# A change to a kernel

A Trainium2 kernel in Tile for eight cores. Each change is traced through the code before it is run; then its result is given, and at the end why.

## The inputs

From the reference program:

~~~python
kernel_name = 'mk_sandwich_d1_jaxref_r8_a16a4b'
~~~

The reference program's inputs, by name, type and shape, before any split over the cores:

~~~text
L0_attn_x: bfloat16 [4, 1024, 128]
L0_attn_ln_g: bfloat16 [128]
L0_attn_ln_b: bfloat16 [128]
L0_attn_w_qkv: bfloat16 [128, 384]
L0_attn_b_qkv: bfloat16 [384]
L0_attn_w_rel: bfloat16 [8, 16]
L0_attn_w_out: bfloat16 [128, 128]
L0_attn_b_out: bfloat16 [128]
L0_ffn_gate_weight: bfloat16 [64, 128]
L0_ffn_e_bias: bfloat16 [64]
L0_ffn_w1: bfloat16 [64, 64, 128]
L0_ffn_w2: bfloat16 [64, 128, 64]
L0_ffn_w3: bfloat16 [64, 64, 128]
L0_ffn_shared_gate: bfloat16 [128, 128]
L0_ffn_shared_up: bfloat16 [128, 128]
L0_ffn_shared_down: bfloat16 [128, 128]
~~~

## The kernel

This version passes the check below. Parts that the changes do not touch are left out, as marked.

~~~python
import contextlib
import math
import numpy as np
import ml_dtypes
import concourse.bass as bass
import concourse.tile as tile
from concourse import mybir
BF = mybir.dt.bfloat16
F32 = mybir.dt.float32
I32 = mybir.dt.int32
ACTF = mybir.ActivationFunctionType
ALU = mybir.AluOpType
AX = mybir.AxisListType
ALL = ("core_a", "core_b", "hbm")
NCORE, NB, T, D, H, HD = 8, 4, 1024, 128, 16, 8
E, NG, CAP = 64, 8, 128
EPS = 1e-5
SCALE = HD ** -0.5
NBF = ml_dtypes.bfloat16
KVW = 256 + 144
# ... lines 21 to 27 left out
def _tables():
# ... lines 29 to 32 left out
    PT = np.zeros((128, T), np.float32)
    for f in range(4):
        for k, (a, b) in enumerate(((sin[:, f], -cos[:, f]), (cos[:, f], sin[:, f]))):
            r = 2 * f + k
            for base, v in ((0, a), (16, b)):
                hi = v.astype(NBF).astype(np.float64)
                PT[base + r] = hi
                PT[base + 8 + r] = v - hi
        PT[66 + 2 * f] = cos[:, f]
        PT[67 + 2 * f] = sin[:, f]
    PT[32] = PT[64] = PT[65] = 1.0
# ... lines 44 to 48 left out
    for r in range(32):
        mk[r, 2 * ((r % 8) // 2) + (r // 16)] = 1.0
    cst = np.concatenate([ident, U, dm, dm, mk], 1).astype(NBF)
    cm = np.zeros((8, 8, 128), np.float32)
    for c in range(8):
        cm[c, :c] = 1.0
    return cst, PT.astype(NBF), cm.reshape(8, 1024).astype(NBF)
def kernel(tc: tile.TileContext, ins: dict, outs: list) -> None:
    nc = tc.nc
    V, A, G, TE = nc.vector, nc.scalar, nc.gpsimd, nc.tensor
    out = outs[0]
    I = {k.replace("L0_attn_", "a_").replace("L0_ffn_", "f_"): v for k, v in ins.items()}
    cst_n, pt_n, cm_n = _tables()
    cst_d = nc.inline_tensor(cst_n, name="c_cst")
    pt_d = nc.inline_tensor(pt_n, name="c_pt")
    cm_d = nc.inline_tensor(cm_n, name="c_cm")
    wscr = [nc.dram_tensor(f"wscr{b}", [E, 128], BF) for b in range(NB)]
    groups = [list(range(8))]
    PS = bass.MemoryType.PSUM
# ... lines 68 to 76 stand in the diff
        m_p = st.enter_context(tc.tile_pool(name="mps", bufs=1, space=PS))
        h_p = st.enter_context(tc.tile_pool(name="hps", bufs=1, space=PS))
        def misc(shape, dt, name):
            return m_p.tile(shape, dt, name=name, tag="misc")
        P = p_p.tile([128, 512], F32, name="P")
        sd = cp.tile([128, NB], F32, name="sd")
        e2 = cp.tile([128, 1], F32, name="e2")
        x_own = cp.tile([128, NB, D], BF, name="x_own")
        wqkv = cp.tile([128, 3 * D], BF, name="wqkv")
        cst = cp.tile([128, cst_n.shape[1]], BF, name="cst")
        ident, U, mkb = cst[:, 0:128], cst[:, 128:256], cst[0:32, 512:520]
        dmk = cst[:, 256:512].rearrange("p (s c) -> p s c", s=2)
        PT = cp.tile([128, 128], BF, name="PT")
        gl = cp.tile([128, 1], BF, name="gl")
        lb = cp.tile([128, 33], BF, name="lb")
        bqr = cp.tile([33, 384], BF, name="bqr")
        wr4 = cp.tile([32, H], BF, name="wr4")
        cm = cp.tile([1, 8, 128], BF, name="cm")
        w1o = cp.tile([128, 4, D], BF, name="w1o")
        w3o = cp.tile([128, 4, D], BF, name="w3o")
        w2o = cp.tile([128, 8, 64], BF, name="w2o")
        wout = cp.tile([128, D], BF, name="wout")
        bout = cp.tile([1, D], BF, name="bout")
        shl = cp.tile([128, 3, D], BF, name="shl")
# ... lines 101 to 116 stand in the diff
            cc.wait_inc(cc.sems[sem], inc, acquire=[dst])
        V.memset(e2[:], EPS * EPS)
# ... lines 119 to 124 stand in the diff
        A.activation(out=junk[:, 0:1], in_=e2[:], func=ACTF.Sqrt)
        V.memset(lb[:], 0.0)
# ... lines 127 to 145 stand in the diff
        mv0 = cp.tile([128, NB, 2], F32, name="mv0")
        r0 = cp.tile([128, NB], F32, name="r0")
        z = cp.tile([128, NB, D], BF, name="z")
        zT = cp.tile([128, NB * 128], BF, name="zT")
        def ln_a(bs):
            for b in bs:
                V.bn_stats(out=stt[:, b, :], in_=x_own[:, b, :])
            for b in bs:
                V.bn_aggr(out=mv0[:, b, :], in_=stt[:, b, :])
            c = slice(bs[0], bs[-1] + 1)
            A.activation(out=sd[:, c], in_=mv0[:, c, 1], func=ACTF.Sqrt, scale=1.0 + EPS, bias=e2[:])
        def ln_b(bs):
            c = slice(bs[0], bs[-1] + 1)
            V.reciprocal(out=r0[:, c], in_=sd[:, c])
            for b in bs:
                V.tensor_scalar(out=z[:, b, :], in0=x_own[:, b, :], scalar1=mv0[:, b, 0:1], scalar2=r0[:, b:b + 1], op0=ALU.subtract, op1=ALU.mult)
        ln_a([0])
        ln_a([1, 2, 3])
        A.activation(out=junk[:, 1:2], in_=sd[:, 3:4], func=ACTF.Exp)
        ln_b([0])
        zps = misc([128, 128], BF, "zps0")
        TE.transpose(zps[:], z[:, 0, :], ident)
        gf = cp.tile([128, 2], F32, name="gf")
        V.tensor_copy(out=gf[:, 0:1], in_=gl[:])
        V.tensor_scalar(out=gf[:, 1:2], in0=gl[:], scalar1=SCALE, scalar2=None, op0=ALU.mult)
        V.tensor_scalar(out=wgk[:, :, 0:64], in0=wqkv[:, D:2 * D].rearrange("p (s c) -> p s c", s=2), scalar1=gf[:, 0:1], scalar2=None, op0=ALU.mult)
        V.tensor_scalar(out=wg_v[:], in0=wqkv[:, 2 * D:3 * D], scalar1=gf[:, 0:1], scalar2=None, op0=ALU.mult)
        V.tensor_copy(out=zT[:, 0:128], in_=zps[:])
        def HDIAG(t, r, s):
            return t[r, :, :].rearrange("p h c -> p (h c)")[:, 1024 * s:1024 * s + 1088].rearrange("p (h c) -> p h c", c=136)[:, :, 0:8]
# ... lines 176 to 184 stand in the diff
                        in1=mkb.unsqueeze(1).to_broadcast([32, H, 8]), op=ALU.mult)
        def kv_mm(b, lane):
            t = h_p.tile([128, 512], F32, name=f"kv{b}", tag=lane)
            zt = zT[:, b * 128:(b + 1) * 128]
            for s in range(2):
                TE.matmul(t[:, s * 128:(s + 1) * 128], lhsT=wgk[:, s, :], rhs=zt, start=True, stop=False)
                TE.matmul(t[:, s * 128:(s + 1) * 128], lhsT=dmk[:, s, :], rhs=PT[:], start=False, stop=True)
            TE.matmul(t[:, 256:384], lhsT=zt, rhs=wg_v[:], start=True, stop=True)
            return t
        def kv_ev(b, t, eng):
            V.tensor_copy(out=kvo[b][:, 0:256], in_=t[:, 0:256])
            o = kvo[b][:, 256:KVW].rearrange("p (h e) -> p h e", e=9)[:, :, 0:8]
            i = t[:, 256:384].rearrange("p (h e) -> p h e", e=8)
            if eng is A:
# ... lines 199 to 209 stand in the diff
                TE.matmul(o, lhsT=rj[:, 4 * c + j, :], rhs=PT[:], start=False, stop=True)
            return t
        def q_ev(b, c, t, eng):
            o = qm[b][:, 4 * c:4 * c + 4, :].rearrange("p j q -> p (j q)")
            if eng is A:
# ... lines 215 to 223 stand in the diff
                        (bout, I["a_b_out"].rearrange("(o p) -> o p", o=1)), (gwl, I["f_gate_weight"][:, :]),
                        (ebb, I["f_e_bias"].rearrange("(o e) -> o e", o=1).partition_broadcast(128))):
            nc.sync.dma_start(out=t_[:], in_=src)
        for k, nm in enumerate(("gate", "up", "down")):
            nc.sync.dma_start(out=shl[:, k, :], in_=I["f_shared_" + nm][:, :])
        nc.sync.dma_start(out=cm[:], in_=cm_d[bass.ds(pid, 1), :].rearrange("o (r q) -> o r q", r=8))
        shT = cp.tile([128, 2, D], BF, name="shT")
        sdT = cp.tile([128, D], BF, name="sdT")
        gwT = cp.tile([128, E], BF, name="gwT")
        obh = cp.tile([1, D], BF, name="obh")
# ... lines 234 to 242 stand in the diff
            def __init__(self, gen, pen):
# ... lines 244 to 254 stand in the diff
            return dict(eng=eng if isinstance(eng, dict) else {eng: ns}, deps=deps, acq=acq, rel=rel, pen=pen)
        def run():
            while True:
                best = None
                for t in tasks:
                    r = t.req
                    if r is None:
                        continue
# ... lines 263 to 290 stand in the diff
            gather(dst, src, sem)
            free["DMA"] = max(free["DMA"], free["Pool"] + 1300) + nbytes / 360
            ev[key] = free["DMA"] + 900
        def g_lnrest():
            yield R("DVE", 88)
            V.reciprocal(out=r0[:, 1:4], in_=sd[:, 1:4])
            for b in range(1, NB):
                t = yield R("DVE", 223)
                V.tensor_scalar(out=z[:, b, :], in0=x_own[:, b, :], scalar1=mv0[:, b, 0:1], scalar2=r0[:, b:b + 1], op0=ALU.subtract, op1=ALU.mult)
            yield R("PE", 200, acq="misc")
# ... lines 301 to 335 stand in the diff
            TE.transpose(tp[:, 384:448], gwl[:], ident[0:64, 0:64])
            yield R("DVE", 331)
# ... lines 338 to 357 stand in the diff
            V.tensor_copy(out=obh[:], in_=obf[:])
            t, _ = yield R("DVE", 130)
            V.tensor_tensor(out=obl[:], in0=obf[:], in1=obh[:], op=ALU.subtract)
            ev["ob"] = t
        def wt(kind, pair):
            r, t = divmod(pair, 4)
            return wta[kind][:, r, t * D:(t + 1) * D]
        total = 16 * NB
        s_t, p_t = {}, {}
        prog = {"ex": -1, "up": 0}
        def g_qk():
# ... lines 369 to 381 stand in the diff
                r, _ = yield R("ACT", 904, deps=deps)
                p = pp.tile([128, 2, 4, 128], BF, name=f"p{n}", tag="p")
                A.activation(out=p[:].rearrange("p i j q -> p (i j q)"), in_=s_t.pop(n)[:].rearrange("p i c -> p (i c)"), func=ACTF.Exp)
                p_t[n] = p
                prog["ex"] = n
                ev[("ex", n)] = r
        def g_pv():
# ... lines 389 to 395 stand in the diff
                p = p_t.pop(n)
# ... lines 397 to 403 stand in the diff
                    spawn(g_fin(b), 100)
        trow = {}
        x2s, yTs, wbs, hms = {}, {}, {}, {}
        def dve(ns=80, **k):
            return R("DVE", ns, **k)
        def g_rstd(var, name, box):
            t = wp.tile([128, 6], F32, name=name, tag="rs")
            v, a, y, t0, w1, t1 = (t[:, i:i + 1] for i in range(6))
            yield dve()
            V.tensor_scalar(out=v, in0=var, scalar1=EPS, scalar2=256.0, op0=ALU.add, op1=ALU.mult)
            yield dve()
            V.tensor_scalar(out=a.bitcast(I32), in0=v.bitcast(I32), scalar1=1, scalar2=None, op0=ALU.logical_shift_right)
            yield dve()
            V.tensor_scalar(out=y.bitcast(I32), in0=a.bitcast(I32), scalar1=-1.0, scalar2=float(0x5F3759DF), op0=ALU.mult, op1=ALU.add)
            yield dve()
            V.scalar_tensor_tensor(out=t0, in0=v, scalar=y, in1=y, op0=ALU.mult, op1=ALU.mult)
            yield dve()
            V.scalar_tensor_tensor(out=w1, in0=t0, scalar=-3.0, in1=y, op0=ALU.add, op1=ALU.mult)
            yield dve()
            V.scalar_tensor_tensor(out=t1, in0=v, scalar=w1, in1=w1, op0=ALU.mult, op1=ALU.mult)
            yield dve()
            r = wp.tile([128, 1], F32, name=name + "r", tag="rr")
            V.scalar_tensor_tensor(out=r[:], in0=t1, scalar=-12.0, in1=w1, op0=ALU.add, op1=ALU.mult)
            box.append(r)
        def g_stats(src, name, box):
            s6 = wp.tile([128, 6], F32, name=f"s6{name}", tag="s6")
            mv = wp.tile([128, 2], F32, name=f"mv{name}", tag="mv")
            yield dve(202)
            V.bn_stats(out=s6[:], in_=src)
            yield dve()
            V.bn_aggr(out=mv[:], in_=s6[:])
            box.append(mv)
            yield from g_rstd(mv[:, 1:2], name, box)
        def g_fin(b):
            o3 = P[:, 0:144].rearrange("p (h e) -> p h e", e=9)
            rec = wp.tile([128, H], F32, name="rec")
            yield dve(deps=[("pv", 16 * b + 15)])
            V.reciprocal(out=rec[:], in_=o3[:, :, 8])
            at = wp.tile([128, H, HD], BF, name="at")
            yield dve(200)
            V.tensor_tensor(out=at[:], in0=o3[:, :, 0:8], in1=rec[:].unsqueeze(2).to_broadcast([128, H, HD]), op=ALU.mult)
            if b + 1 < NB:
                r, _ = yield dve(200)
                V.memset(P[:, 0:144], 0.0)
                ev[("at", b)] = r
# ... lines 449 to 455 stand in the diff
            op = misc([128, D], F32, "op")
            TE.matmul(op[:], lhsT=aT[:], rhs=wout[:], start=True, stop=False)
            TE.matmul(op[:], lhsT=ones[0:1, 0:128], rhs=obh[:], start=False, stop=False)
            TE.matmul(op[:], lhsT=ones[0:1, 0:128], rhs=obl[:], start=False, stop=True)
            box = []
# ... lines 461 to 467 stand in the diff
            x2s[b] = x2
            box = []
            yield from g_stats(x2[:], f"b{b}", box)
            mv, r = box
            y = wp.tile([128, D], F32, name="y")
            yh = wp.tile([128, 2, D], BF, name="yh")
            yield dve(200)
            V.tensor_scalar(out=y[:], in0=x2[:], scalar1=mv[:, 0:1], scalar2=r[:], op0=ALU.subtract, op1=ALU.mult)
            yield dve(130)
            V.tensor_copy(out=yh[:, 0, :], in_=y[:])
            yield dve(200)
            V.tensor_tensor(out=yh[:, 1, :], in0=y[:], in1=yh[:, 0, :], op=ALU.subtract)
            yield R("PE", 140, acq="misc")
# ... lines 481 to 487 stand in the diff
            ev[("yT", b)] = r
            yield R("PE", 100, acq="misc", deps=("gwT",))
# ... lines 490 to 496 stand in the diff
            V.tensor_scalar(out=sc[:], in0=sc[:], scalar1=0.5, scalar2=0.5, op0=ALU.mult, op1=ALU.add)
            sf = wp.tile([128, E], F32, name="sf")
            yield dve(130)
            V.tensor_tensor(out=sf[:], in0=sc[:], in1=ebb[:], op=ALU.add)
            t8 = wp.tile([128, NG, 8], F32, name="t8")
            yield dve(560)
            for g in range(NG):
                V.max(out=t8[:, g, :], in_=sf[:, 8 * g:8 * g + 8])
            gs = wp.tile([128, 2, NG], F32, name="gs")
            yield dve()
            V.tensor_tensor(out=gs[:, 0, :], in0=t8[:, :, 0], in1=t8[:, :, 1], op=ALU.add)
            yield dve()
            V.max(out=gs[:, 1, :], in_=gs[:, 0, :])
            gm = wp.tile([128, NG], F32, name="gm")
            yield dve()
            V.tensor_scalar(out=gm[:], in0=gs[:, 0, :], scalar1=gs[:, 1, 3:4], scalar2=None, op0=ALU.is_ge)
            tm = wp.tile([128, E], F32, name="tm")
            yield dve(130)
            V.tensor_tensor(out=tm[:].rearrange("p (g e) -> p g e", g=NG), in0=sf[:].rearrange("p (g e) -> p g e", g=NG),
                            in1=gm[:].unsqueeze(2).to_broadcast([128, NG, 8]), op=ALU.mult)
            k8 = wp.tile([128, 8], F32, name="k8")
            yield dve(130)
            V.max(out=k8[:], in_=tm[:])
            rp = wp.tile([128, E], F32, name="rp")
            yield dve(130)
            V.match_replace(out=rp[:], in_to_replace=k8[:], in_values=tm[:], imm_value=-1e30)
            M = wp.tile([128, E], BF, name="M")
            yield dve(130)
            V.tensor_tensor(out=M[:], in0=rp[:], in1=tm[:], op=ALU.not_equal)
# ... lines 526 to 532 stand in the diff
            wsum = wp.tile([128, 2], F32, name="wsum")
            yield dve(130)
            V.tensor_tensor(out=w[:], in0=sc[:], in1=M[:], op=ALU.mult)
            yield dve(130)
            V.tensor_reduce(out=wsum[:, 0:1], in_=w[:], axis=AX.X, op=ALU.add)
            yield dve()
            V.tensor_scalar(out=wsum[:, 0:1], in0=wsum[:, 0:1], scalar1=1e-20, scalar2=None, op0=ALU.add)
            yield dve()
            V.reciprocal(out=wsum[:, 1:2], in_=wsum[:, 0:1])
            yield dve(130)
            V.tensor_scalar(out=w[:], in0=w[:], scalar1=wsum[:, 1:2], scalar2=1.25, op0=ALU.mult, op1=ALU.mult)
            yield R("PE", 380, acq="misc", deps=[("cn", b)] + ([("trow", b)] if b else []))
            po = misc([128, E], F32, "po")
            TE.matmul(po[:], lhsT=U, rhs=M[:], start=True, stop=False)
            if b > 0:
                TE.matmul(po[:], lhsT=ones[0:1, 0:128], rhs=trow[b][:], start=False, stop=False)
# ... lines 549 to 565 stand in the diff
            wbs[b] = wb
# ... lines 567 to 579 stand in the diff
        chunks = [(b, c) for b in range(NB) for c in range(17)]
        wchunks = [(b, c) for b in range(NB) for c in range(16)]
        downs = {b: 0 for b in range(NB)}
        def want(n):
            t = 0
            for b in range(NB):
                lo, hi = (16 * (b + 1) + 7, 16 * (b + 2) + 7) if b < 2 else (16 * (b + 1) + 7, 64)
                t += 17 * min(max((n - lo) / (hi - lo), 0), 1)
            return t
        def pace():
            return -700 if prog["ex"] >= 63 or want(prog["ex"]) > prog["up"] else 400
        def acc_of(b):
            c = 144 if b % 2 == 0 else 272
            return P[:, c:c + 128]
        def down_done(b):
            downs[b] += 1
            if downs[b] == 17:
                spawn(g_out(b), 100)
        def g_up(lane):
# ... lines 599 to 608 stand in the diff
                    TE.matmul(hp[:, 0:128], lhsT=shT[:, 0, :], rhs=yb, start=True, stop=True)
                    TE.matmul(hp[:, 256:384], lhsT=shT[:, 1, :], rhs=yb, start=True, stop=True)
                else:
# ... lines 612 to 628 stand in the diff
            down_done(b)
        def g_w(lane):
            while wchunks:
                b, c = wchunks.pop(0)
                r, e = yield R({"Pool": 620, "DVE": 200} if b == 3 else {"Pool": 620}, 0, deps=[("hm", b, c), ("wb", b)], pen=300)
                hw = mp.tile([128, 256], BF, name="hw", tag=lane)
                ENG[e].tensor_tensor(out=hw[:], in0=hms[b][:, 2 * c:2 * c + 2, :].rearrange("p a t -> p (a t)"),
                                     in1=wbs[b][:, 2 * c:2 * c + 2, :].rearrange("p a t -> p (a t)"), op=ALU.mult)
                yield R("PE", 132, deps=[("accfree", b), ("wta", 2)], pen=300)
                for i in range(2):
                    TE.matmul(acc_of(b), lhsT=hw[:, 128 * i:128 * i + 128], rhs=wt(2, 2 * c + i), start=False, stop=False, skip_group_check=True)
                down_done(b)
        def g_out(b):
            box = []
            acc = acc_of(b)
            yield from g_stats(acc, f"c{b}", box)
            mv, r = box
            f = wp.tile([128, D], F32, name="f")
            yield dve(223)
            V.tensor_scalar(out=f[:], in0=acc, scalar1=mv[:, 0:1], scalar2=r[:], op0=ALU.subtract, op1=ALU.mult)
            if b + 2 < NB:
                t, _ = yield dve(200)
                V.memset(acc, 0.0)
                ev[("accfree", b + 2)] = t
            yield dve(200)
            V.tensor_tensor(out=fio[b][:], in0=f[:], in1=x2s[b][:], op=ALU.add)
            yield from g_gather(("fi", b), fia[b][:], fio[b][:], 8 + b, 128 * 8 * 256)
            yield R("SP", 60, deps=[("fi", b)])
            nc.sync.dma_start(out=out[b].rearrange("(r p) d -> p r d", p=128), in_=fia[b][:])
        ev[("accfree", 0)] = ev[("accfree", 1)] = 0
        spawn(g_qk(), 0)
        spawn(g_ex(), 0)
# ... lines 661 to 675 stand in the diff
            spawn(g_w(f"w{i}"), 300)
        run()
~~~

## The check

Each version is built for the chip and then run in the instruction-level simulator with its race detector on. The run must end, and the outputs must be finite and agree with the reference within bounds. A version can fail by a data race, a semaphore race, a deadlock, NaN or inf, wrong values, a read of memory that it has not written, or a refusal by the build. The simulator fills memory that was never written with NaN and refuses most reads of bytes that still belong to an earlier tile. Tile gives a tile its slot at its first write; tiles of one tag take their slots in the order in which the code first writes them, while other ready work may be reordered; a deadlock over slots is found when the kernel is built. The race detector takes semaphore waits and drains, with what follows from them, as order. Queue order serves between TensorE's matmuls and transposes, except in the row-tile case below; on another engine it does not order a compute instruction's write after an earlier compute instruction's read, whatever the distance. It also counts as data races, when nothing orders them, two engines on one PSUM bank and 32-partition quadrant, reads included; two matmuls from different row tiles of one tiling mode into one bank and quadrant; and two Pool instructions in which different Q7 cores both read or both write the same 16 partitions, the cores being counted from each operand's start partition. A wait on an engine's compute instruction covers its earlier compute instructions. Most reads of SBUF or PSUM bytes last written under another tensor's name are refused, padding included.

## Change 1, to the kernel above

~~~diff
--- before.py
+++ after.py
@@ -68,9 +68,9 @@
     ET = mybir.EngineType
     with contextlib.ExitStack() as st:
         cp = st.enter_context(tc.tile_pool(name="cp", bufs=1))
-        wp = st.enter_context(tc.tile_pool(name="wp", bufs=2))
+        wp = st.enter_context(tc.tile_pool(name="wp", bufs=3))
         pp = st.enter_context(tc.tile_pool(name="pp", bufs=4))
-        mp = st.enter_context(tc.tile_pool(name="mp", bufs=3))
+        mp = st.enter_context(tc.tile_pool(name="mp", bufs=2))
         bp = st.enter_context(tc.tile_pool(name="bp", bufs=1))
         s_p = st.enter_context(tc.tile_pool(name="sps", bufs=2, space=PS))
         p_p = st.enter_context(tc.tile_pool(name="pps", bufs=1, space=PS))
@@ -101,16 +101,19 @@
         gwl = cp.tile([E, D], BF, name="gwl")
         ebb = cp.tile([128, E], BF, name="ebb")
         kvo = [cp.tile([128, KVW], BF, name=f"kvo{b}") for b in range(NB)]
-        kva = [cp.tile([128, 8, KVW], BF, name=f"kva{b}") for b in range(NB)]
+        kva = [cp.tile([128, 8, KVW], BF, name=f"kva{b}") if b else None for b in range(NB)]
         wto = cp.tile([128, 12, D], BF, name="wto")
         wta = [cp.tile([128, 8, 4 * D], BF, name=f"wta{k}") for k in range(3)]
+        ko0 = cp.tile([128, 256], BF, name="ko0")
+        ka0 = cp.tile([128, 8, 256], BF, name="ka0")
+        va0 = cp.tile([128, 8, 144], BF, name="va0")
         cno = [cp.tile([128, E], BF, name=f"cno{b}") for b in range(NB)]
         cna = [cp.tile([128, 8, E], BF, name=f"cna{b}") for b in range(NB)]
         fio = [cp.tile([128, D], BF, name=f"fio{b}") for b in range(NB)]
         fia = [cp.tile([128, 8, D], BF, name=f"fia{b}") for b in range(NB)]
         qm = [cp.tile([128, H, 128], BF, name=f"qm{b}") for b in range(NB)]
-        shared = [t[:] for t in kva] + [t[:] for t in wta] + [t[:] for t in cna] + [t[:] for t in fia]
-        cc = st.enter_context(tc.collective(replica_groups=groups, shared_outs=shared, sems=15))
+        shared = [ka0[:], va0[:]] + [t[:] for t in kva[1:]] + [t[:] for t in wta] + [t[:] for t in cna] + [t[:] for t in fia]
+        cc = st.enter_context(tc.collective(replica_groups=groups, shared_outs=shared, sems=16))
         st.enter_context(tc.manual_schedule(engines={ET.PE, ET.Activation, ET.DVE, ET.Pool}))
         def gather(dst, src, sem):
             inc = cc.remote_dma_broadcast_einops(dst, src, remote_sem=cc.sems[sem], repeat="R p c -> S p R c")
@@ -119,6 +122,8 @@
         nc.sync.dma_start(out=x_own[:], in_=I["a_x"].rearrange("b p d -> p b d"))
         pid = nc.sync.partition_id()
         nc.sync.dma_start(out=wqkv[:], in_=I["a_w_qkv"][:, :])
+        for i in range(4):
+            (nc.gpsimd if i else nc.sync).dma_start(out=wr4[8 * i:8 * i + 8, :], in_=I["a_w_rel"][:, :])
         nc.sync.dma_start(out=PT[:], in_=pt_d[:, bass.ds(pid * 128, 128)])
         nc.sync.dma_start(out=bqr[32:33, :], in_=I["a_b_qkv"].rearrange("(o c) -> o c", o=1))
         junk = cp.tile([128, 2], F32, name="junk")
@@ -127,19 +132,18 @@
         nc.scalar.dma_start(out=cst[:], in_=cst_d[:, :])
         nc.scalar.dma_start(out=gl[:], in_=I["a_ln_g"].rearrange("(p o) -> p o", o=1))
         nc.scalar.dma_start(out=lb[:, 32:33], in_=I["a_ln_b"].rearrange("(p o) -> p o", o=1))
-        for i in range(4):
-            nc.sync.dma_start(out=wr4[8 * i:8 * i + 8, :], in_=I["a_w_rel"][:, :])
         wqm = cp.tile([128, H + 1, 128], BF, name="wqm")
         rj = cp.tile([128, H + 1, 128], BF, name="rj")
         wgk = cp.tile([128, 2, 128], BF, name="wgk")
         wg_v = cp.tile([128, D], BF, name="wg_v")
         ones = cp.tile([128, 144], BF, name="ones")
         zer = cp.tile([128, 400], BF, name="zer")
+        V.memset(wgk[:], 0.0)
         V.memset(wqm[:], 0.0)
-        V.memset(wgk[:], 0.0)
+        G.memset(kvo[0][:, 256:KVW], 1.0)
         G.memset(rj[:], 0.0)
         G.memset(ones[:], 1.0)
-        for b in range(NB):
+        for b in range(1, NB):
             G.memset(kvo[b][:, 256:KVW], 1.0)
         G.memset(zer[:], 0.0)
         stt = cp.tile([128, NB, 6], F32, name="st0")
@@ -176,9 +180,9 @@
         br = P[0:33, 0:256]
         TE.matmul(br, lhsT=lb[:], rhs=wqkv[:, 0:2 * D], start=True, stop=False)
         TE.matmul(br, lhsT=ident[32:33, 0:33], rhs=bqr[32:33, 0:2 * D], start=False, stop=True)
-        A.activation(out=dmk[32:33, :, 0:64], in_=P[32:33, 128:256].rearrange("p (s c) -> p s c", s=2), func=ACTF.Copy)
+        V.tensor_copy(out=dmk[32:33, :, 0:64], in_=P[32:33, 128:256].rearrange("p (s c) -> p s c", s=2))
         for s in range(2):
-            A.activation(out=HDIAG(rj, slice(32, 33), s), in_=P[32:33, 64 * s:64 * s + 64].rearrange("p (j d) -> p j d", d=8), func=ACTF.Copy, scale=SCALE)
+            V.tensor_scalar(out=HDIAG(rj, slice(32, 33), s), in0=P[32:33, 64 * s:64 * s + 64].rearrange("p (j d) -> p j d", d=8), scalar1=SCALE, scalar2=None, op0=ALU.mult)
         for s in range(2):
             V.tensor_scalar(out=HDIAG(wqm, slice(0, 128), s), in0=wqkv[:, 64 * s:64 * s + 64].rearrange("p (j d) -> p j d", d=8), scalar1=gf[:, 1:2], scalar2=None, op0=ALU.mult)
         G.tensor_tensor(out=rj[0:32, 0:H, 66:74], in0=wr4[:].unsqueeze(2).to_broadcast([32, H, 8]),
@@ -199,11 +203,22 @@
                 A.activation(out=o, in_=i, func=ACTF.Copy)
             else:
                 V.tensor_copy(out=o, in_=i)
-        t = kv_mm(0, "hA")
-        kv_ev(0, t, A)
-        gather(kva[0][:], kvo[0][:], 0)
+        tk = h_p.tile([128, 256], F32, name="k0", tag="hA")
+        tv = h_p.tile([128, 128], F32, name="v0", tag="hB")
+        for s in range(2):
+            TE.matmul(tk[:, s * 128:(s + 1) * 128], lhsT=wgk[:, s, :], rhs=zT[:, 0:128], start=True, stop=False)
+            TE.matmul(tk[:, s * 128:(s + 1) * 128], lhsT=dmk[:, s, :], rhs=PT[:], start=False, stop=True)
+        V.tensor_copy(out=ko0[:], in_=tk[:])
+        gather(ka0[:], ko0[:], 0)
+        TE.matmul(tv[:], lhsT=zT[:, 0:128], rhs=wg_v[:], start=True, stop=True)
+        A.activation(out=kvo[0][:, 256:KVW].rearrange("p (h e) -> p h e", e=9)[:, :, 0:8], in_=tv[:].rearrange("p (h e) -> p h e", e=8), func=ACTF.Copy)
+        gather(va0[:], kvo[0][:, 256:KVW], 15)
+        def lane_tile(lane, name, dt=F32):
+            if lane[0] == "h":
+                return h_p.tile([128, 512], dt, name=name, tag=lane)
+            return s_p.tile([128, 512], dt, name=name, tag="s")
         def q_mm(b, c, lane):
-            t = h_p.tile([128, 512], F32, name=f"q{b}_{c}", tag=lane)
+            t = lane_tile(lane, f"q{b}_{c}")
             for j in range(4):
                 o = t[:, j * 128:(j + 1) * 128]
                 TE.matmul(o, lhsT=wqm[:, 4 * c + j, :], rhs=zT[:, b * 128:(b + 1) * 128], start=True, stop=False)
@@ -215,9 +230,6 @@
                 A.activation(out=o, in_=t[:], func=ACTF.Copy)
             else:
                 V.tensor_copy(out=o, in_=t[:])
-        for c in range(4):
-            t = q_mm(0, c, "hB" if c % 2 else "hA")
-            q_ev(0, c, t, V if c % 2 else A)
         for t_, src in ((w1o, I["f_w1"].rearrange("e f h -> (e f) h").rearrange("(t p) h -> p t h", p=128)),
                         (w3o, I["f_w3"].rearrange("e f h -> (e f) h").rearrange("(t p) h -> p t h", p=128)),
                         (w2o, I["f_w2"].rearrange("e h f -> h e f")), (wout, I["a_w_out"][:, :]),
@@ -234,9 +246,9 @@
         obl = cp.tile([1, D], BF, name="obl")
         LAT = {"PE": 230, "ACT": 150, "DVE": 130, "Pool": 180, "SP": 100}
         ENG = {"DVE": V, "Pool": G, "ACT": A}
-        free = {"PE": 12300, "ACT": 11800, "DVE": 12800, "Pool": 9900, "SP": 10000, "DMA": 10000}
-        ev = {("kv", 0): 12300, "start": 0}
-        locks = {"misc": 0, "hA": 0, "hB": 0, "P": 0}
+        free = {"PE": 6000, "ACT": 6400, "DVE": 6400, "Pool": 7200, "SP": 7000, "DMA": 9500}
+        ev = {("kv", 0): 9500, ("v", 0): 10500, "start": 6000, "w": 8500, "rj": 6500}
+        locks = {"misc": 6000, "hA": 6500, "hB": 6500, "SA": 0, "SB": 0}
         holder = {}
         tasks = []
         class Task:
@@ -244,11 +256,15 @@
                 self.gen, self.pen, self.ready, self.req = gen, pen, 0, None
                 self.advance(None)
             def advance(self, v):
+                cur[:] = [self]
                 try:
                     r = self.gen.send(v)
                     self.req = r
                 except StopIteration:
                     self.req = None
+        cur = []
+        def tasks_lane():
+            return cur[0].lane
         def spawn(gen, pen):
             tasks.append(Task(gen, pen))
         def R(eng, ns, deps=(), acq=None, rel=None, pen=None):
@@ -263,28 +279,36 @@
                     if any(d not in ev for d in r["deps"]):
                         continue
                     a = r["acq"]
-                    if a is not None and holder.get(a) not in (None, t):
-                        continue
+                    if a is not None:
+                        a = [q for q in ((a,) if isinstance(a, str) else a) if holder.get(q) is None]
+                        if not a:
+                            continue
+                        a = min(a, key=lambda q: locks[q])
                     at = max([t.ready] + [ev[d] for d in r["deps"]] + ([locks[a]] if a else []))
                     e, st_ = min(((e, max(free[e], at)) for e in r["eng"]), key=lambda q: q[1] + r["eng"][q[0]])
                     pen = r["pen"] if r["pen"] is not None else t.pen
                     pen = pen() if callable(pen) else pen
-                    score = st_ + pen
+                    score = st_ + max(pen - 0.4 * (st_ - at), min(pen, -200))
                     if best is None or score < best[0]:
-                        best = (score, st_, e, t)
+                        best = (score, st_, e, t, a)
                 if best is None:
                     break
-                _, st_, e, t = best
+                _, st_, e, t, a = best
                 r = t.req
-                fin = st_ + r["eng"][e]
+                ns = r["eng"][e]
+                if e == "PE" and st_ < 12500:
+                    ns *= 1.6
+                fin = st_ + ns
                 free[e] = fin
                 t.ready = fin + LAT[e]
-                if r["acq"]:
-                    holder[r["acq"]] = t
+                if a:
+                    holder[a] = t
+                    t.lane = a
                 if r["rel"]:
-                    holder[r["rel"]] = None
-                    locks[r["rel"]] = t.ready
-                t.advance((t.ready, e))
+                    q = t.lane
+                    holder[q] = None
+                    locks[q] = t.ready
+                t.advance((t.ready, a if a else e))
             assert all(t.req is None for t in tasks), [t.req for t in tasks if t.req]
         def g_gather(key, dst, src, sem, nbytes):
             yield R("Pool", 60, pen=-100)
@@ -301,35 +325,34 @@
             zps = misc([128, 384], BF, "zps")
             for b in range(1, NB):
                 TE.transpose(zps[:, (b - 1) * 128:b * 128], z[:, b, :], ident)
-            t, _ = yield R("DVE", 331, rel="misc")
+            t, _ = yield R("DVE", 331, rel=True)
             V.tensor_copy(out=zT[:, 128:512], in_=zps[:])
             ev["zT"] = t
         def g_kv(b):
-            yield R("PE", 350, deps=("zT",), acq="hA")
-            t = kv_mm(b, "hA")
+            yield R("PE", 350, deps=("zT",), acq=("hA", "hB"))
+            t = kv_mm(b, tasks_lane())
             yield R("DVE", 331)
             V.tensor_copy(out=kvo[b][:, 0:256], in_=t[:, 0:256])
-            yield R("DVE", 198, rel="hA")
+            yield R("DVE", 198, rel=True)
             V.tensor_copy(out=kvo[b][:, 256:KVW].rearrange("p (h e) -> p h e", e=9)[:, :, 0:8], in_=t[:, 256:384].rearrange("p (h e) -> p h e", e=8))
             yield from g_gather(("kv", b), kva[b][:], kvo[b][:], b, 128 * 8 * KVW * 2)
-        def g_q(b, lane):
-            for c in range(4):
-                yield R("PE", 540, deps=("zT",), acq=lane)
-                t = q_mm(b, c, lane)
-                r, e = yield R({"DVE": 598, "ACT": 900}, 0, rel=lane)
-                q_ev(b, c, t, ENG[e])
-            ev[("q", b)] = r
+        def g_q(b, c, lanes):
+            yield R("PE", 540, deps=("zT", "rj") if b else ("rj",), acq=lanes, pen=lambda: 0 if not b else (220 + b if prog["ex"] < 16 * b - 8 else -300))
+            t = q_mm(b, c, tasks_lane())
+            r, e = yield R({"DVE": 598, "ACT": 478 if b < 2 else 1500}, 0, rel=True)
+            q_ev(b, c, t, ENG[e])
+            ev[("q", b, c)] = r
         def g_wto(k):
-            yield R("PE", 270, acq="hB", deps=("start",))
-            tp = h_p.tile([128, 512], BF, name="wtp", tag="hB")
+            yield R("PE", 270, acq=("hA", "hB"), deps=("w",))
+            tp = lane_tile(tasks_lane(), "wtp", BF)
             for i in range(4):
                 src = w1o[:, i, :] if k == 0 else w3o[:, i, :] if k == 1 else w2o[:, 2 * i:2 * i + 2, :].rearrange("p e f -> p (e f)")
                 TE.transpose(tp[:, i * 128:(i + 1) * 128], src, ident)
-            yield R("DVE", 598, rel="hB")
+            yield R("DVE", 598, rel=True)
             V.tensor_copy(out=wto[:, 4 * k:4 * k + 4, :], in_=tp[:].rearrange("p (t c) -> p t c", t=4))
             yield from g_gather(("wta", k), wta[k][:], wto[:, 4 * k:4 * k + 4, :].rearrange("p t c -> p (t c)"), 12 + k, 128 * 8 * 1024)
         def g_small():
-            yield R("PE", 250, acq="misc")
+            yield R("PE", 250, acq="misc", deps=("w",))
             tp = misc([128, 512], BF, "wts")
             for k in range(3):
                 TE.transpose(tp[:, k * 128:(k + 1) * 128], shl[:, k, :], ident)
@@ -338,20 +361,20 @@
             V.tensor_copy(out=shT[:], in_=tp[:, 0:256].rearrange("p (t c) -> p t c", t=2))
             yield R("DVE", 198)
             V.tensor_scalar(out=sdT[:], in0=tp[:, 256:384], scalar1=0.5, scalar2=None, op0=ALU.mult)
-            t, _ = yield R("DVE", 131, rel="misc")
+            t, _ = yield R("DVE", 131, rel=True)
             V.tensor_copy(out=gwT[:], in_=tp[:, 384:448])
             ev["gwT"] = t
             yield R("PE", 100, acq="misc")
             bvp = misc([128, 1], F32, "bvp")
             TE.matmul(bvp[:], lhsT=wqkv[:, 2 * D:3 * D], rhs=lb[:, 32:33], start=True, stop=False)
             TE.matmul(bvp[:], lhsT=bqr[32:33, 2 * D:3 * D], rhs=ones[32:33, 0:1], start=False, stop=True)
-            yield R("DVE", 70, rel="misc")
+            yield R("DVE", 70, rel=True)
             bvb = cp.tile([128, 1], BF, name="bvb")
             V.tensor_copy(out=bvb[:], in_=bvp[:])
             yield R("PE", 70, acq="misc")
             obp = misc([1, D], F32, "obp")
             TE.matmul(obp[:], lhsT=bvb[:], rhs=wout[:], start=True, stop=True)
-            yield R("DVE", 200, rel="misc")
+            yield R("DVE", 200, rel=True)
             obf = cp.tile([1, D], F32, name="obf")
             V.tensor_tensor(out=obf[:], in0=obp[:], in1=bout[:], op=ALU.add)
             yield R("DVE", 130)
@@ -369,13 +392,16 @@
             for n in range(total):
                 b, m = divmod(n, 16)
                 kt, s = divmod(m, 2)
-                deps = [("kv", b)] + ([("ex", n - 2)] if n >= 2 else []) + ([("q", b)] if b else [])
+                deps = [("kv", b)] + ([("ex", n - 2)] if n >= 2 else []) + [("q", b, c) for c in range(4)]
                 r, _ = yield R("PE", 530, deps=deps)
                 t = s_p.tile([128, 2, 512], F32, name=f"s{n}", tag="s")
+                holder["SA"] = holder["SB"] = None if n == total - 1 else t
                 for i in range(2):
-                    TE.matmul(t[:, i, :], lhsT=kva[b][:, kt, 128 * s:128 * s + 128], rhs=qm[b][:, 8 * s + 4 * i:8 * s + 4 * i + 4, :], start=True, stop=True)
+                    TE.matmul(t[:, i, :], lhsT=(kva[b] if b else ka0)[:, kt, 128 * s:128 * s + 128], rhs=qm[b][:, 8 * s + 4 * i:8 * s + 4 * i + 4, :], start=True, stop=True)
                 s_t[n] = t
                 ev[("qk", n)] = r
+                if n == total - 1:
+                    locks["SA"], locks["SB"] = r + 1100, r + 1100
         def g_ex():
             for n in range(total):
                 deps = [("qk", n)] + ([("pv", n - 4)] if n >= 4 else [])
@@ -389,7 +415,7 @@
             for n in range(total):
                 b, m = divmod(n, 16)
                 kt, s = divmod(m, 2)
-                deps = [("ex", n)] + ([("at", b - 1)] if b and m == 0 else [])
+                deps = [("ex", n)] + ([("v", 0)] if n == 0 else []) + ([("at", b - 1)] if b and m == 0 else [])
                 r, _ = yield R("PE", 210, deps=deps)
                 if n == 0:
                     TE.matmul(P[:, 0:400], lhsT=zer[:, 0:128], rhs=zer[:, 0:400], start=True, stop=False, skip_group_check=True)
@@ -397,7 +423,7 @@
                 for i in range(2):
                     for j in range(4):
                         h = 4 * (2 * s + i) + j
-                        TE.matmul(P[:, 9 * h:9 * h + 9], lhsT=p[:, i, j, :], rhs=kva[b][:, kt, 256 + 9 * h:265 + 9 * h],
+                        TE.matmul(P[:, 9 * h:9 * h + 9], lhsT=p[:, i, j, :], rhs=kva[b][:, kt, 256 + 9 * h:265 + 9 * h] if b else va0[:, kt, 9 * h:9 * h + 9],
                                   start=False, stop=(kt == 7), skip_group_check=True)
                 ev[("pv", n)] = r
                 if m == 15:
@@ -449,7 +475,7 @@
             yield R("PE", 70, acq="misc")
             atp = misc([128, 128], BF, "atp")
             TE.transpose(atp[:], at[:].rearrange("p h e -> p (h e)"), ident)
-            yield dve(131, rel="misc")
+            yield dve(131, rel=True)
             aT = wp.tile([128, 128], BF, name="aT")
             V.tensor_copy(out=aT[:], in_=atp[:])
             yield R("PE", 220, acq="misc", deps=("ob",))
@@ -461,7 +487,7 @@
             yield from g_stats(op[:], f"a{b}", box)
             mv, r = box
             x2 = cp.tile([128, D], F32, name=f"x2_{b}")
-            yield dve(223, rel="misc")
+            yield dve(223, rel=True)
             V.tensor_scalar(out=x2[:], in0=op[:], scalar1=mv[:, 0:1], scalar2=r[:], op0=ALU.subtract, op1=ALU.mult)
             yield dve(200)
             V.tensor_tensor(out=x2[:], in0=x2[:], in1=x_own[:, b, :], op=ALU.add)
@@ -481,7 +507,7 @@
             yp = misc([128, 256], BF, "yp")
             TE.transpose(yp[:, 0:128], yh[:, 0, :], ident)
             TE.transpose(yp[:, 128:256], yh[:, 1, :], ident)
-            r, _ = yield dve(331, rel="misc")
+            r, _ = yield dve(331, rel=True)
             yT = cp.tile([128, 2, 128], BF, name=f"yT{b}")
             V.tensor_copy(out=yT[:], in_=yp[:].rearrange("p (t c) -> p t c", t=2))
             yTs[b] = yT
@@ -490,7 +516,7 @@
             lg = misc([128, E], F32, "lg")
             TE.matmul(lg[:], lhsT=yT[:, 0, :], rhs=gwT[:], start=True, stop=False)
             TE.matmul(lg[:], lhsT=yT[:, 1, :], rhs=gwT[:], start=False, stop=True)
-            yield R("ACT", 110, rel="misc", pen=-600)
+            yield R("ACT", 110, rel=True, pen=-600)
             sc = wp.tile([128, E], F32, name="sc")
             A.activation(out=sc[:], in_=lg[:], func=ACTF.Tanh, scale=0.5)
             yield dve(100)
@@ -526,7 +552,7 @@
             yield R("PE", 60, acq="misc")
             cn = misc([128, E], F32, "cn")
             TE.matmul(cn[:], lhsT=ones[:, 0:128], rhs=M[:], start=True, stop=True)
-            yield dve(130, rel="misc")
+            yield dve(130, rel=True)
             V.tensor_copy(out=cno[b][:], in_=cn[:])
             yield from g_gather(("cn", b), cna[b][:], cno[b][:], 4 + b, 131072)
             w = wp.tile([128, E], F32, name="w")
@@ -549,17 +575,17 @@
             for r_ in range(8):
                 TE.matmul(po[:], lhsT=cm[0:1, r_, :], rhs=cna[b][0:1, r_, :], start=False, stop=(r_ == 7))
             W = wp.tile([128, E], BF, name="W")
-            yield dve(130, rel="misc")
+            yield dve(130, rel=True)
             V.scalar_tensor_tensor(out=W[:], in0=po[:], scalar=float(CAP), in1=w[:], op0=ALU.is_lt, op1=ALU.mult)
             yield R("PE", 70, acq="misc")
             wtp = misc([E, 128], BF, "wtp2")
             TE.transpose(wtp[:], W[:], ident)
-            yield dve(131, rel="misc")
+            yield dve(131, rel=True)
             wT = wp.tile([E, 128], BF, name="wT")
             V.tensor_copy(out=wT[:], in_=wtp[:])
-            yield R("SP", 60)
+            yield R("SP", 60, deps=[("accfree", b)])
             nc.sync.dma_start(out=wscr[b][:, :], in_=wT[:])
-            wb = bp.tile([128, 32, 128], BF, name=f"wb{b}")
+            wb = bp.tile([128, 32, 128], BF, name=f"wb{b}", tag=f"wb{b % 2}")
             for par in range(2):
                 src = wscr[b][:, :].rearrange("(p two) t -> two p t", two=2)[par:par + 1]
                 nc.sync.dma_start(out=wb[64 * par:64 * par + 64, :, :], in_=src.to_broadcast([64, 32, 128]))
@@ -567,13 +593,13 @@
             ev[("wb", b)] = free["SP"] + 7000
             if b + 1 < NB:
                 tot = wp.tile([1, E], F32, name="tot")
-                yield dve(600, pen=600)
+                yield dve(600, pen=200)
                 V.tensor_reduce(out=tot[:], in_=cna[b][0:1, :, :].rearrange("p r e -> p e r"), axis=AX.X, op=ALU.add)
                 if b > 0:
-                    yield dve(130, pen=600)
+                    yield dve(130, pen=200)
                     V.tensor_tensor(out=tot[:], in0=tot[:], in1=trow[b][:], op=ALU.add)
                 tr = wp.tile([1, E], BF, name="trow")
-                r, _ = yield dve(130, pen=600)
+                r, _ = yield dve(130, pen=200)
                 V.tensor_scalar(out=tr[:], in0=tot[:], scalar1=256.0, scalar2=None, op0=ALU.min)
                 trow[b + 1] = tr
                 ev[("trow", b + 1)] = r
@@ -599,10 +625,9 @@
             while chunks:
                 b, c = chunks.pop(0)
                 n = 128 if c == 16 else 256
-                yield R("PE", n + 10, deps=[("yT", b), ("wta", 0), ("wta", 1)], acq=lane, pen=pace)
-                prog["up"] += 1
+                yield R("PE", n + 10, deps=[("yT", b), ("wta", 0), ("wta", 1)] + ([("accfree", 2)] if b == 3 else []), acq=lane, pen=-100)
                 if b not in hms:
-                    hms[b] = bp.tile([128, 33, 128], BF, name=f"hm{b}")
+                    hms[b] = bp.tile([128, 33, 128], BF, name=f"hm{b}", tag=f"hm{b % 3}")
                 yb = yTs[b][:, 0, :]
                 hp = h_p.tile([128, 512], F32, name=f"h{b}_{c}", tag=lane)
                 if c == 16:
@@ -612,17 +637,45 @@
                     for k in range(2):
                         for i in range(2):
                             TE.matmul(hp[:, 256 * k + 128 * i:256 * k + 128 * i + 128], lhsT=wt(k, 2 * c + i), rhs=yb, start=True, stop=True)
-                yield R("ACT", n + 10, pen=pace)
+                hm = hms[b][:, 2 * c:2 * c + n // 128, :].rearrange("p a t -> p (a t)")
+                yield R("ACT", n + 10, pen=-100)
                 th = mp.tile([128, 256], BF, name="th", tag="th" + lane)
-                A.activation(out=th[:, 0:n], in_=hp[:, 0:n], func=ACTF.Tanh, scale=0.5)
-                yield dve(n + 75, pen=150)
-                u = mp.tile([128, 256], BF, name="u", tag="u" + lane)
-                V.scalar_tensor_tensor(out=u[:, 0:n], in0=th[:, 0:n], scalar=1.0, in1=hp[:, 0:n], op0=ALU.add, op1=ALU.mult)
-                t, _ = yield dve(n + 75, pen=150, rel=lane)
-                V.tensor_tensor(out=hms[b][:, 2 * c:2 * c + n // 128, :].rearrange("p a t -> p (a t)"), in0=u[:, 0:n], in1=hp[:, 256:256 + n], op=ALU.mult)
+                if prog["ex"] < 63:
+                    A.activation(out=th[:, 0:n], in_=hp[:, 0:n], func=ACTF.Tanh, scale=0.5)
+                    yield dve(n + 75, pen=150)
+                    u = mp.tile([128, 256], BF, name="u", tag="u" + lane)
+                    V.scalar_tensor_tensor(out=u[:, 0:n], in0=th[:, 0:n], scalar=1.0, in1=hp[:, 0:n], op0=ALU.add, op1=ALU.mult)
+                    t, _ = yield dve(n + 75, pen=150, rel=True)
+                    V.tensor_tensor(out=hm, in0=u[:, 0:n], in1=hp[:, 256:256 + n], op=ALU.mult)
+                else:
+                    A.activation(out=th[:, 0:n], in_=hp[:, 0:n], func=ACTF.Silu)
+                    t, _ = yield dve(n + 75, pen=150, rel=True)
+                    V.scalar_tensor_tensor(out=hm, in0=th[:, 0:n], scalar=2.0, in1=hp[:, 256:256 + n], op0=ALU.mult, op1=ALU.mult)
                 ev[("hm", b, c)] = t
                 if c == 16:
                     spawn(g_sdown(b), 300)
+        def g_up4(lane):
+            while len(chunks) > 2:
+                if chunks[0][1] >= 15:
+                    return
+                (b, c), _ = chunks.pop(0), chunks.pop(0)
+                yield R("PE", 530, deps=[("yT", b), ("wta", 0), ("wta", 1), ("ex", 63)], acq=lane, pen=-100)
+                if b not in hms:
+                    hms[b] = bp.tile([128, 33, 128], BF, name=f"hm{b}", tag=f"hm{b % 3}")
+                hp = s_p.tile([128, 2, 512], F32, name=f"H{b}_{c}", tag="s")
+                for k in range(2):
+                    for i in range(4):
+                        TE.matmul(hp[:, k, 128 * i:128 * i + 128], lhsT=wt(k, 2 * c + i), rhs=yTs[b][:, 0, :], start=True, stop=True)
+                yield R("ACT", 490, pen=-100)
+                th = mp.tile([128, 512], BF, name="th4", tag="th4" + lane)
+                A.activation(out=th[:], in_=hp[:, 0, :], func=ACTF.Silu)
+                t, _ = yield dve(600, pen=150, rel=True)
+                V.scalar_tensor_tensor(out=hms[b][:, 2 * c:2 * c + 4, :].rearrange("p a t -> p (a t)"), in0=th[:], scalar=2.0, in1=hp[:, 1, :], op0=ALU.mult, op1=ALU.mult)
+                ev[("hm", b, c)] = ev[("hm", b, c + 1)] = t
+        def g_tail():
+            yield R("SP", 0, deps=[("ex", 63)])
+            spawn(g_up4("SA"), 400)
+            spawn(g_up4("SB"), 400)
         def g_sdown(b):
             yield R("PE", 66, deps=[("hm", b, 16), ("accfree", b)])
             TE.matmul(acc_of(b), lhsT=hms[b][:, 32, :], rhs=sdT[:], start=False, stop=False, skip_group_check=True)
@@ -661,15 +714,18 @@
         spawn(g_pv(), 50)
         spawn(g_lnrest(), 100)
         spawn(g_kv(1), 110)
-        spawn(g_q(1, "hA"), 150)
         spawn(g_wto(0), 160)
         spawn(g_wto(1), 170)
         spawn(g_wto(2), 180)
         spawn(g_kv(2), 200)
         spawn(g_kv(3), 220)
         spawn(g_small(), 230)
-        spawn(g_q(2, "hB"), 240)
-        spawn(g_q(3, "hA"), 250)
+        for c in range(4):
+            spawn(g_q(0, c, ("hA", "hB", "SA", "SB")), 0)
+        for b in range(1, NB):
+            for c in range(4):
+                spawn(g_q(b, c, ("hA", "hB")), 200)
+        spawn(g_tail(), 0)
         spawn(g_up("hA"), 400)
         spawn(g_up("hB"), 401)
         for i in range(3):
~~~

### Trace

1. Hunks in order.
 - Pools: `wp` goes from 2 to 3 slots per tag, `mp` from 3 to 2.
 - `kva[0]` becomes None; `ko0`, `ka0`, `va0` are added; `shared` lists `ka0`, `va0` and `kva[1:]`; `sems=16`.
 - The `wr4` loads move earlier, three of them to the gpsimd queue. Memsets are reordered, with `kvo[0]` first on GpSimd.
 - The bias copies out of `P` go from ScalarE to VectorE.
 - The first K/V gather splits into K (sem 0) and V (sem 15). `lane_tile` may take a tag `s` slot. The eager q loop for b=0 goes away.
 - Scheduler: new `free`, `ev`, `locks`, tuple locks, `t.lane`, `cur`, a new score, `rel=True`.
 - `g_kv`, `g_q`, `g_wto` take whichever lane is open; `g_qk` and `g_pv` use `ka0`/`va0` for b=0.
 - `wb` has tag `wb{b%2}`, `hm` has `hm{b%3}`; there are Silu branches, `g_up4`, `g_tail` and new spawns.

2. Semaphores. Uses are kv 1..3 through `g_gather(..., b, ...)`, cn at `4 + b` (4..7), fi at `8 + b` (8..11), wta at `12 + k` (12..14), then `gather(ka0[:], ko0[:], 0)` and `gather(va0[:], kvo[0][:, 256:KVW], 15)`. That is 16 distinct indices, 0..15, each used once. No wait can be met by another gather's increments.

3. Who writes the gathered bytes? `ko0` is filled by `V.tensor_copy(out=ko0[:], in_=tk[:])`, 256 columns, of which `tk` has both halves written (s=0 and 1). The V source starts as `G.memset(kvo[0][:, 256:KVW], 1.0)`, then ScalarE writes 8 of every 9 columns, leaving the ones column. The memset of kvo[0] survives because it was moved ahead of `range(1, NB)`. `kvo[0][:, 0:256]` is now unwritten; does anything read it? Only `kv_ev` and the old gather touched it, and neither is called now.

4. Readers of K/V for b=0: `(kva[b] if b else ka0)[:, kt, 128*s:...]` reaches column 255 of 256. `va0[:, kt, 9*h:9*h+9]` ends at 9*15+9 = 144. For b=3, `kva[3]` still has 400 columns and offset 256 + 9h, ending at 400. Indices fit.

5. Bias copies. `dmk[32:33,...]` and `HDIAG(rj, slice(32,33), s)` are written from `P[32:33]` by VectorE, one PSUM input, start partition 32 on both sides, bf16 into SBUF. These are legal. The `P` matmuls come first and `g_pv`'s zeroing matmul follows; all are accesses of tile `P`, so Tile inserts the waits.

6. wr4: all four 8-row pieces are still written (`8*i` = 0, 8, 16, 24) before `G.tensor_tensor` reads it. `nc.gpsimd` DMAs are plain copies. Ordered through the tile.

7. PSUM banks: `s` holds 2 slots of 2 banks = 4, `P` 1, misc 1, `hA` and `hB` 1 each, 8 in all. `lane_tile` for "SA" gives `[128, 512]` under tag `s`, smaller than the tag's largest tile. No growth.

8. Does the `s` tag ever have three tiles with readers not yet emitted? Before attention, only `g_q(0, c, ("hA","hB","SA","SB"))` can take SA or SB, one tile per held lane, so at most two. `g_qk` at n=0 has deps `("q", b, c) for c in range(4)`, which are set after each `q_ev`, so every such tile has been read. It then sets `holder["SA"] = holder["SB"] = t`, blocking others. For a middle trip, n=30 waits for `("ex", 28)`, so s28 has been read and only s29 is live. At n=63 the holders become None while s62/s63 may be unread, but `g_up4` requires `("ex", 63)`. Two slots suffice throughout.

9. Re-entry of locks: the new filter demands `holder.get(q) is None`, with no exception for the same task. Does any task acquire twice without release? `g_small` acquires misc, releases at gwT, acquires for bvp, releases, acquires for obp, releases. `g_fin` pairs atp, op, yp, lg, cn, po and wtp2 each with `rel=True`. `g_up` and `g_up4` release on each trip, in both of `g_up`'s branches. None is left held. The missing "P" lock has no user among the printed tasks.

10. `cur` and `t.lane`. `t.lane = a` is set before `t.advance`, and `advance` sets `cur[:] = [self]` before resuming. `tasks_lane()` is called immediately after the acquiring yield. A nested `spawn` overwrites `cur`, but no generator calls `tasks_lane()` after a spawn. The returned tuple is `(t.ready, a if a else e)`; the engine is used only in `g_q` and `g_w`, whose yields there acquire nothing, so `ENG[e]` gets an engine name.

11. Tag reuse of `wb`. wb2 takes wb0's slot. `yield R("SP", 60, deps=[("accfree", b)])` makes b=2 wait until `g_out(0)` has cleared acc, which follows 17 downs, so all `g_w` reads of wb0 have been emitted. wb3 likewise follows `g_out(1)`. No circle: `g_out(0)` needs nothing from batch 2.

12. Tag reuse of `hm`. hm3 takes hm0's slot. `g_up` has `[("accfree", 2)] if b == 3`. `g_up4` lacks that term: can it write hm3 before the last hm0 reads are emitted? Its deps include `("yT", 3)` and `("ex", 63)`. Batch 0's `g_fin` starts near ex 15; with about 900 ns per exp, ex 63 is some 43 us later and yT3 several us beyond. Batch 0 needs its routing chain, 7 us for wb and 16 × 620 ns ≈ 10 us of Pool. That ends well ahead. Chunks also pop in batch order, so 51 earlier chunks precede. The path stays a margin, not a proof; if reached early it could be a slot deadlock.

13. `g_up4` shapes: it returns when `chunks[0][1] >= 15`, so c ≤ 14 and `2*c+4` ≤ 32 of 33 rows; the second popped chunk is (b, c+1). `hp[:, k, 128*i:...]` fills two whole banks; ScalarE reads bank k=0, VectorE reads `th` and bank k=1. One PSUM input each. If either lane returns early, `g_up` drains the rest, and both `("hm", b, c)` and `c+1` are set.

14. Arithmetic: the old branch gives (tanh(h/2)+1)·h·up = 2·silu(h)·up; the new gives silu(h)·2·up. Same value, and the rest (`sdT` half, the weights) is unaffected. Silu is a listed ScalarE function; a table load precedes it.

15. `mp` with 2 slots: `th`, `u` and `hw` tags are per lane with one tile in flight, so 2 suffice. `wp` with 3 only relaxes waits. Space: hm falls from 33792 to 25344 B and wb from 32768 to 16384 B, while K/V adds 512 B, `th4` 4096 B and wp about 5 KiB. The total falls.

16. Weighing. No certain fault appears. The riskiest new access is hm3's first write from `g_up4`, closed by the long distance to `("yT", 3)` and the chunk order rather than by a dependency. The `s` tag sharing is closed by `holder["SA"] = holder["SB"]` and the `("ex", 63)` term. The forecast is a pass, with slot deadlock as the main alternative.

Verdict before the run: it passes the check (chance of passing: 77 in 100).

### Result

The version passed the check.

## Why change 1 passed

A near version deadlocked:

~~~text
concourse.bass_interp.DeadlockException: Deadlock detected!
Tile M_2290 (needed by I-2299, InstTensorTensor from kernel.py::551) is waiting for a slot of tag 'M' (without tag= or offset=, a tile's tag is its name) of pool 'wp' (bufs=2); all of that tag's slots are held by M_1376, M_2037.
If the tiles on a line above must be live at the same time, raise bufs= for their tag or give some of them another tag.
Core 0, ins I-2302, InstMatmult from kernel.py::554 deadlocked waiting for instruction I-2299, InstTensorTensor from kernel.py::551 to complete in instruction I-2302
[cut]
~~~

From that version to this one:

~~~diff
--- before.py
+++ after.py
@@ -69,5 +69,5 @@
     with contextlib.ExitStack() as st:
         cp = st.enter_context(tc.tile_pool(name="cp", bufs=1))
-        wp = st.enter_context(tc.tile_pool(name="wp", bufs=2))
+        wp = st.enter_context(tc.tile_pool(name="wp", bufs=3))
         pp = st.enter_context(tc.tile_pool(name="pp", bufs=4))
         mp = st.enter_context(tc.tile_pool(name="mp", bufs=2))
@@ -289,5 +289,5 @@
                     pen = r["pen"] if r["pen"] is not None else t.pen
                     pen = pen() if callable(pen) else pen
-                    score = st_ + pen
+                    score = st_ + max(pen - 0.4 * (st_ - at), min(pen, -200))
                     if best is None or score < best[0]:
                         best = (score, st_, e, t, a)
@@ -594,11 +594,11 @@
             if b + 1 < NB:
                 tot = wp.tile([1, E], F32, name="tot")
-                yield dve(600, pen=600)
+                yield dve(600, pen=200)
                 V.tensor_reduce(out=tot[:], in_=cna[b][0:1, :, :].rearrange("p r e -> p e r"), axis=AX.X, op=ALU.add)
                 if b > 0:
-                    yield dve(130, pen=600)
+                    yield dve(130, pen=200)
                     V.tensor_tensor(out=tot[:], in0=tot[:], in1=trow[b][:], op=ALU.add)
                 tr = wp.tile([1, E], BF, name="trow")
-                r, _ = yield dve(130, pen=600)
+                r, _ = yield dve(130, pen=200)
                 V.tensor_scalar(out=tr[:], in0=tot[:], scalar1=256.0, scalar2=None, op0=ALU.min)
                 trow[b + 1] = tr
~~~

The likeliest place to break is `wp`'s tag `M`. `g_fin` writes it by `op=ALU.not_equal` and last reads it in `TE.matmul(po[:], lhsT=U, rhs=M[:], ...)`. For b > 0 that read waits for `("trow", b)`, which the previous batch emits only after its own `po`. So batches can hold M while the chain lags.

The near version had `bufs=2` and emitted the trow steps with `pen=600`, in a score where waiting earned nothing. Its message shows M_2290 needing a slot while M_1376 and M_2037 held both, and matmul I-2302 (line 554, the `cn` product) waiting for I-2299 (line 551, the write of M). PE order is fixed by `manual_schedule`, so the `po` matmul that would free a slot was likely queued behind I-2302. Which batches held the slots is not printed.

Here `bufs=3` gives M three slots: with four batches only batch 3's M needs a slot back, batch 0's, and `po` of batch 0 waits for `("cn", 0)` but for no trow. `pen=200` and the score term that falls with `st_ - at` lower the score of a waiting trow step, which favours emitting it sooner. Which of the three edits alone suffices was not run. That both slots of M were held comes from the message; that a last reader was emitted too late is read from the code.

On a chip. No chip run of this version is shown, and a pass in the simulator leaves that open.

The trace in hindsight. The forecast was right, but the deciding risk was not examined. Step 15 treated `wp` in one clause, "only relaxes waits": true, yet `bufs=3` is what gives M its third slot, and no step followed M from `not_equal` to `po` or linked it to `trow`. Recounted: hm 33792 to 25344 B, wb 32768 to 16384 B, K/V plus 512 B, th4 4096 B, 16 semaphores and 8 PSUM banks all hold. Step 12 rested on estimated times rather than a dependency for hm3 in `g_up4`; the pass settles that for this build only. Its slot doubt is thus answered by the run, not by a printed line. Step 16 ranked that doubt first; slot deadlock was the right kind, on the wrong tag.

To carry over. When a change to a hand-made issue order touches priorities or `bufs`, count for each tag the tiles whose last reader waits on a low-priority chain across batches, and compare that with the slots.
